# A change to a kernel

A Trainium2 kernel in Tile for eight cores. Each change is traced through the code before it is run; then its result is given, and at the end why.

## The inputs

From the reference program:

~~~python
kernel_name = 'mk_flamingo_gated_d1_seqx_r2_16b317'
~~~

The reference program's inputs, by name, type and shape, before any split over the cores:

~~~text
x: bfloat16 [16, 256, 1024]
ctx_1024: bfloat16 [16, 256, 512]
mask_Bx1x2048_ff1: bfloat16 [16, 1, 1024]
mask_Bx1x1024_ff1: bfloat16 [16, 1, 512]
g_xattn: bfloat16 [1]
g_ffn: bfloat16 [1]
L0_xattn_wq: bfloat16 [256, 256]
L0_xattn_bq: bfloat16 [256]
L0_xattn_wk: bfloat16 [256, 256]
L0_xattn_bk: bfloat16 [256]
L0_xattn_wv: bfloat16 [256, 256]
L0_xattn_bv: bfloat16 [256]
L0_xattn_wo: bfloat16 [256, 256]
L0_xattn_bo: bfloat16 [256]
L0_xattn_gamma: bfloat16 [256]
L0_xattn_beta: bfloat16 [256]
L0_ffn_w1: bfloat16 [1024, 1024]
L0_ffn_w3: bfloat16 [1024, 1024]
L0_ffn_w2: bfloat16 [1024, 1024]
L0_ffn_wr: bfloat16 [8, 1024]
~~~

## The kernel

This version passes the check below.

~~~python
import numpy as np
import ml_dtypes
import concourse.bass as bass
import concourse.tile as tile
from concourse import mybir
from concourse.libnrt import CoreAddress, get_dma_mask_from_physical, logical_to_physical_core_id
AF = mybir.ActivationFunctionType
ALU = mybir.AluOpType
AX = mybir.AxisListType
BF = mybir.dt.bfloat16
F32 = mybir.dt.float32
ENG = mybir.EngineType
EPS = 1e-5
CORES = ("core_a", "core_b", "hbm")
def input_shard_spec():
    return {
        "x": (CORES, None, None),
        "ctx_1024": (CORES, None, None),
        "mask_Bx1x2048_ff1": (CORES, None, None),
        "mask_Bx1x1024_ff1": (CORES, None, None),
        "L0_ffn_w1": (CORES, None),
        "L0_ffn_w3": (CORES, None),
        "L0_ffn_w2": (CORES, None),
    }
def _rank0_route(arm):
    lg = arm.logical
    base = lg - lg % 8
    phys = [logical_to_physical_core_id(base + q, arm.node_id_4) for q in range(8)]
    mine = get_dma_mask_from_physical(int(arm) % 128, phys[0])
    bits = {q: bin(get_dma_mask_from_physical(phys[q], phys[0])).count("1") for q in range(1, 8)}
    far = {q: int(n < 16) for q, n in bits.items()}
    tot = [sum(n for q, n in bits.items() if far[q] == f) for f in range(2)]
    ca = CoreAddress.from_physical(phys[0])
    return lg % 8, dict(pid=ca.pnc, routing_id=ca.rid, dma_engine_mask=mine), far, tot
def kernel(tc, ins, outs):
    nc = tc.nc
    out = outs[0]
    x, ctx = ins["x"], ins["ctx_1024"]
    mask, mcond = ins["mask_Bx1x2048_ff1"], ins["mask_Bx1x1024_ff1"]
    cen = (np.eye(256) - 1.0 / 256).reshape(2, 128, 256).transpose(1, 0, 2).reshape(128, 512)
    ident_d = nc.inline_tensor(np.eye(128).astype(ml_dtypes.bfloat16), name="identd")
    cen_d = nc.inline_tensor(cen.astype(ml_dtypes.bfloat16), name="cend")
    iota_d = nc.inline_tensor(np.tile(np.arange(8.0), (128, 1)).astype(np.float32), name="iotad")
    with (
        tc.tile_pool(name="per", bufs=1) as P,
        tc.tile_pool(name="wk", bufs=2) as K,
        tc.tile_pool(name="psm", bufs=2, space=bass.MemoryType.PSUM) as PSM,
        tc.tile_pool(name="psz", bufs=2, space=bass.MemoryType.PSUM) as PSZ,
        tc.tile_pool(name="psh", bufs=4, space=bass.MemoryType.PSUM) as PSH,
        tc.manual_schedule(),
    ):
        def pm(shape, dt, name):
            return PSM.tile(shape, dt, name=name, tag="m")
        def pz(shape, dt, name):
            return PSZ.tile(shape, dt, name=name, tag="z")
        def ph(shape, dt, name):
            return PSH.tile(shape, dt, name=name, tag="h")
        V, S, G_, T = nc.vector, nc.scalar, nc.gpsimd, nc.tensor
        S.preload_act_table_set("natural_log_exp_and_others")
        ctx_sb = P.tile([128, 2, 2, 512], BF, name="ctx_sb")
        x_sb = [P.tile([128, 2, 1024], BF, name=f"x_sb{b}", tag=f"xh{b}") for b in range(2)]
        wst = P.tile([128, 4, 2, 256], BF, name="wst")
        rows = P.tile([28, 128], BF, name="rows")
        mrow8 = P.tile([8, 128], BF, name="mrow8")
        ident_t = P.tile([128, 128], BF, name="ident_t")
        cen_t = P.tile([128, 512], BF, name="cen_t")
        iota_t = P.tile([128, 8], F32, name="iota_t")
        qkb = P.tile([128, 512], BF, name="qkb")
        maskr = P.tile([128, 2, 1024], BF, name="maskr")
        betar = P.tile([128, 256], BF, name="betar")
        gam = P.tile([128, 256], BF, name="gam")
        g2 = P.tile([128, 2], BF, name="g2")
        wnat = [K.tile([128, 1024], BF, name=f"wnat{i}", tag="wnat", bufs=2) for i in range(3)]
        wr_nat = P.tile([8, 1024], BF, name="wr_nat")
        ident = ident_t[:]
        cen_sb = cen_t[:].rearrange("p (c o) -> p c o", c=2)
        def wload(e, i, n):
            e.dma_start(out=wst[:, i], in_=ins["L0_xattn_" + n][:].rearrange("(oc p) c -> p oc c", p=128))
        def bload(e, dst, src):
            e.dma_start(out=dst, in_=src.rearrange("(cc p) t -> p cc t", p=128))
        def vload(e, dst, n):
            e.dma_start(out=dst, in_=ins["L0_xattn_" + n][:].rearrange("(a p) -> a p", p=128))
        wTs = [K.tile([128, 8, 128], BF, name=f"wTs{i}", tag="wTs", bufs=2) for i in range(3)]
        wTb = [P.tile([128, 8, 8, 128], BF, name=f"wTb{i}") for i in range(3)]
        recv = P.tile([128, 7, 2, 2, 2, 512], BF, name="recv")
        usend = P.tile([128, 2, 32], F32, name="usend")
        urecv = [P.tile([128, 8, 32], F32, name=f"urecv{h}") for h in range(2)]
        shared = [*[w[:] for w in wTb], recv[:], *[u[:] for u in urecv]]
        cm = tc.collective(replica_groups=[list(range(8))], shared_outs=shared, sems=13)
        cc_ = cm.__enter__()
        s_w, s_u, s_x = cc_.sems[0:3], cc_.sems[3:5], cc_.sems[5:13]
        zeros = P.tile([128, 512], BF, name="zeros")
        V.memset(zeros[:], 0.0)
        V.memset(qkb[:], 0.0)
        V.memset(betar[:], 0.0)
        V.memset(maskr[:], 0.0)
        wload(nc.sync, 0, "wq")
        wload(S, 1, "wk")
        nc.sync.dma_start(out=ident_t[:], in_=ident_d[:, :])
        S.dma_start(out=mrow8[:], in_=mcond[:].rearrange("b o (j p) -> (b o j) p", p=128))
        nc.sync.dma_start(out=wnat[0][:], in_=ins["L0_ffn_w1"][:, :])
        bload(nc.sync, ctx_sb[:, 0], ctx[0])
        G_.dma_start(out=g2[:, 0:1], in_=ins["g_xattn"][:].partition_broadcast(128))
        G_.dma_start(out=g2[:, 1:2], in_=ins["g_ffn"][:].partition_broadcast(128))
        G_.dma_start(out=qkb[0:1, 0:256], in_=ins["L0_xattn_bq"][:].unsqueeze(0))
        G_.dma_start(out=qkb[0:1, 256:512], in_=ins["L0_xattn_bk"][:].unsqueeze(0))
        G_.dma_start(out=betar[0:1, :], in_=ins["L0_xattn_beta"][:].unsqueeze(0))
        bload(nc.sync, x_sb[0][:], x[0])
        wload(nc.sync, 2, "wo")
        nc.sync.dma_start(out=cen_t[:], in_=cen_d[:, :])
        wload(nc.sync, 3, "wv")
        G_.dma_start(out=maskr[0:1], in_=mask[:].rearrange("b o t -> o b t"))
        G_.dma_start(out=gam[:], in_=ins["L0_xattn_gamma"][:].partition_broadcast(128))
        vload(G_, rows[0:2, :], "bv")
        vload(G_, rows[2:4, :], "bo")
        G_.dma_start(out=rows[4:20, :], in_=mask[:].rearrange("b o (j p) -> (b o j) p", p=128))
        bload(nc.sync, ctx_sb[:, 1], ctx[1])
        bload(nc.sync, x_sb[1][:], x[1])
        nc.sync.dma_start(out=wnat[1][:], in_=ins["L0_ffn_w3"][:, :])
        nc.sync.dma_start(out=wr_nat[:], in_=ins["L0_ffn_wr"][:, :])
        nc.sync.dma_start(out=iota_t[:], in_=iota_d[:, :])
        eps_t = P.tile([128, 1], F32, name="eps_t")
        V.memset(eps_t[:], EPS)
        nhalf = P.tile([128, 2], F32, name="nhalf")
        V.memset(nhalf[:], -0.5)
        none2 = P.tile([128, 2], F32, name="none2")
        V.memset(none2[:], -1.0)
        scr = P.tile([1, 4], F32, name="scr")
        ones = P.tile([128, 128], BF, name="ones")
        pb = [P.tile([128, 2, 128], BF, name=f"pb{b}") for b in range(2)]
        row0 = P.tile([128, 128], BF, name="row0")
        warm = ph([128, 512], F32, "warm")
        def fill(n):
            for _ in range(n):
                T.matmul(warm[:], lhsT=zeros[:, 0:128], rhs=zeros[:], start=True, stop=True)
        fill(9)
        wst6 = P.tile([128, 8, 6], F32, name="wst6")
        wmv = P.tile([128, 8, 2], F32, name="wmv")
        wrs = P.tile([128, 8], F32, name="wrs")
        wn = P.tile([128, 4, 2, 256], BF, name="wn")
        def rsqrt_act(dst, src, scale=1.0):
            S.activation(dst, src, AF.Ln, bias=eps_t[:], scale=scale)
            S.activation(dst, dst, AF.Exp, scale=-0.5)
        def wstats(i):
            for k in (2 * i, 2 * i + 1):
                V.bn_stats(wst6[:, k], wst[:, i, k % 2])
            for k in (2 * i, 2 * i + 1):
                V.bn_aggr(wmv[:, k], wst6[:, k])
        def wnorm(e, i):
            for k in (2 * i, 2 * i + 1):
                e.tensor_scalar(wn[:, i, k % 2], wst[:, i, k % 2], wmv[:, k, 0:1], wrs[:, k : k + 1], ALU.subtract, ALU.mult)
        wqkT = P.tile([128, 2, 512], BF, name="wqkT")
        woT = P.tile([128, 2, 256], BF, name="woT")
        mc = P.tile([128, 24], F32, name="mc")
        cols = P.tile([128, 4], BF, name="cols")
        wsum = P.tile([128, 1], F32, name="wsum")
        w1c = P.tile([128, 1024], BF, name="w1c")
        qk = [K.tile([128, 4, 512], BF, name=f"qk{b}", tag="qk", bufs=3) for b in range(2)]
        def qk_stage(b, j, e, pool=pm):
            q_ps = pool([128, 512], F32, "q_ps")
            for c in range(2):
                T.matmul(q_ps[:], lhsT=ctx_sb[:, b, c, j * 128 : j * 128 + 128], rhs=wqkT[:, c], start=(c == 0), stop=False)
            T.matmul(q_ps[:], lhsT=row0[:], rhs=qkb[:], start=False, stop=True)
            m = mc[:, b * 4 + j : b * 4 + j + 1]
            if e is S:
                S.activation(qk[b][:, j], q_ps[:], AF.Copy, scale=m)
            else:
                V.tensor_scalar(qk[b][:, j], q_ps[:], m, None, ALU.mult)
        def s_stage(b):
            s_ps = pm([128, 2, 32], F32, "s_ps")
            for g in range(2):
                for j in range(4):
                    for i in range(4):
                        h = g * 128 + i * 32
                        T.matmul(s_ps[32 * i : 32 * i + 32, g], lhsT=qk[b][:, j, h : h + 32], rhs=qk[b][:, j, 256 + h : 256 + h + 32], start=(j == 0), stop=(j == 3), tile_position=(0, 32 * i))
            return s_ps
        def s_exp(s_ps):
            mx = K.tile([128, 2], F32, name="mx")
            V.reduce_max(mx[:], s_ps[:], axis=AX.X)
            sm = K.tile([128, 2, 32], F32, name="sm")
            V.tensor_tensor(sm[:], s_ps[:], mx[:].unsqueeze(2).to_broadcast([128, 2, 32]), ALU.subtract)
            S.activation(sm[:], sm[:], AF.Exp, scale=1.0 / 90.0)
            return sm
        def s_fin(b, sm):
            se = K.tile([128, 2], F32, name="se")
            V.reduce_sum(se[:], sm[:], axis=AX.X)
            V.reciprocal(se[:], se[:])
            for i in range(4):
                sl = slice(32 * i, 32 * i + 32)
                V.tensor_tensor(pb[b][sl, :, 32 * i : 32 * i + 32], sm[sl], se[sl].unsqueeze(2).to_broadcast([32, 2, 32]), ALU.mult)
        xmv = [K.tile([128, 2, 2], F32, name=f"xmv{b}", tag="xmv") for b in range(2)]
        xr = [K.tile([128, 2], F32, name=f"xr{b}", tag="xr") for b in range(2)]
        xmu = [K.tile([128, 2, 2], BF, name=f"xmu{b}", tag="xmu") for b in range(2)]
        def xstat(b, c):
            xs6 = K.tile([128, 2, 6], F32, name="xs6")
            for h in range(2):
                V.bn_stats(xs6[:, h], x_sb[b][:, c, h * 512 : h * 512 + 512])
            V.bn_aggr(xmv[b][:, c], xs6[:])
        def xmean(b):
            G_.tensor_scalar(xmu[b][:, :, 0], xmv[b][:, :, 0], -1.0, None, ALU.mult)
            G_.tensor_tensor(xmu[b][:, :, 1], xmv[b][:, :, 0], xmu[b][:, :, 0], ALU.add)
            G_.tensor_scalar(xmu[b][:, :, 1], xmu[b][:, :, 1], -1.0, None, ALU.mult)
        def rsqrt_pool(dst, src, scale):
            G_.tensor_scalar(dst, src, scale, EPS, ALU.mult, ALU.add)
            G_.tensor_tensor(dst, dst, nhalf[:], ALU.pow)
        at = [K.tile([128, 2, 256], BF, name=f"at{b}", tag="at") for b in range(2)]
        mt = [K.tile([128, 2, 256], BF, name=f"mt{b}", tag="mt") for b in range(2)]
        brow = [K.tile([128, 256], BF, name=f"brow{b}", tag="brow") for b in range(2)]
        def a_stage(b):
            a_ps = pm([128, 2, 256], F32, "a_ps")
            for g in range(2):
                T.matmul(a_ps[:, g], lhsT=pb[b][:, g], rhs=woT[:, g], start=True, stop=True)
            if b == 0:
                S.copy(at[b][:], a_ps[:])
            else:
                S.copy(at[b][:], a_ps[:])
        def m_stage(b):
            m_ps = [pm([128, 256], F32, "m_ps") for c in range(2)]
            for c in range(2):
                for g in range(2):
                    T.matmul(m_ps[c][:], lhsT=wn[:, 3, g, c * 128 : c * 128 + 128], rhs=at[b][:, g], start=(g == 0), stop=False)
                T.matmul(m_ps[c][:], lhsT=ident, rhs=cen_sb[:, c], start=False, stop=True)
            V.tensor_scalar(mt[b][:, 0], m_ps[0][:], xr[b][:, 0:1], None, ALU.mult)
            S.activation(mt[b][:, 1], m_ps[1][:], AF.Copy, scale=xr[b][:, 1:2])
            b_ps = pz([1, 256], F32, "b_ps")
            for g in range(2):
                T.matmul(b_ps[:], lhsT=cols[:, g : g + 1], rhs=at[b][:, g], start=(g == 0), stop=False)
            for g in range(2):
                T.matmul(b_ps[:], lhsT=cols[:, 2 + g : 3 + g], rhs=cen_sb[:, g], start=False, stop=False)
            return b_ps
        def b_stage(b, b_ps):
            for g in range(2):
                for q in range(2):
                    T.matmul(b_ps[:], lhsT=xmu[b][:, g, q : q + 1], rhs=mt[b][:, g], start=False, stop=(g == 1 and q == 1))
            V.tensor_copy(brow[b][0:1, :], b_ps[:])
        xbT = [K.tile([128, 8, 256], BF, name=f"xbT{b}", tag="qk", bufs=3) for b in range(2)]
        xb_ps = {}
        def xb_mm(b, jj, pool):
            p = xb_ps[b, jj] = pool([128, 2, 256], F32, "xb_ps")
            for q in range(2):
                ts = slice((2 * jj + q) * 128, (2 * jj + q) * 128 + 128)
                for c in range(2):
                    T.matmul(p[:, q, c * 128 : c * 128 + 128], lhsT=x_sb[b][:, c, ts], rhs=ident, start=(q == 0 and c == 0), stop=False)
        def xb_bias(b, jj):
            for q in range(2):
                ts = slice((2 * jj + q) * 128, (2 * jj + q) * 128 + 128)
                T.matmul(xb_ps[b, jj][:, q], lhsT=maskr[:, b, ts], rhs=betar[:], start=False, stop=(q == 1))
        def xb_evac(b, jj, e):
            (S.copy if e is S else V.tensor_copy)(xbT[b][:, 2 * jj : 2 * jj + 2], xb_ps.pop((b, jj))[:])
        xT = P.tile([128, 2, 8, 256], BF, name="xT")
        z_ps = {}
        def z_mm(b, jj):
            p = pz([128, 2, 256], F32, "z_ps")
            z_ps[b, jj] = p
            for q in range(2):
                ts = slice((2 * jj + q) * 128, (2 * jj + q) * 128 + 128)
                for c in range(2):
                    T.matmul(p[:, q], lhsT=x_sb[b][:, c, ts], rhs=mt[b][:, c], start=(q == 0 and c == 0), stop=False)
        def z_bias(b, jj):
            T.matmul(z_ps[b, jj][:], lhsT=row0[:], rhs=brow[b][:].unsqueeze(1).to_broadcast([128, 2, 256]), start=False, stop=True)
        def z_sq(b, jj, act):
            p = z_ps[b, jj]
            ss = K.tile([128, 2], F32, name="ss")
            for q in range(2):
                junk = K.tile([128, 256], BF, name="junk")
                S.activation(junk[:], p[:, q], AF.Square, accum_out=ss[:, q : q + 1])
            rm = K.tile([128, 2], F32, name="rm")
            if act:
                rsqrt_act(rm[:], ss[:], scale=1.0 / 256)
            else:
                rsqrt_pool(rm[:], ss[:], 1.0 / 256)
            return rm
        def z_y(b, jj, rm, e):
            p = z_ps.pop((b, jj))
            V.tensor_tensor(rm[:], rm[:], mc[:, 8 + b * 8 + 2 * jj : 10 + b * 8 + 2 * jj], ALU.mult)
            y = K.tile([128, 2, 256], BF, name="y")
            for q in range(2):
                V.scalar_tensor_tensor(y[:, q], p[:, q], rm[:, q : q + 1], gbc[:], ALU.mult, ALU.mult)
                if e is G_:
                    G_.tensor_tensor(xT[:, b, 2 * jj + q], y[:, q], xbT[b][:, 2 * jj + q], ALU.add)
            if e is V:
                V.tensor_tensor(xT[:, b, 2 * jj : 2 * jj + 2], y[:], xbT[b][:, 2 * jj : 2 * jj + 2], ALU.add)
        def z_post(b, jj, act, e):
            z_y(b, jj, z_sq(b, jj, act), e)
        x1 = P.tile([128, 2, 2, 2, 512], BF, name="x1")
        n6 = [K.tile([128, 2, 2, 6], F32, name=f"n6{b}", tag="n6") for b in range(2)]
        nmv = [K.tile([128, 2, 2], F32, name=f"nmv{b}", tag="nmv") for b in range(2)]
        rr = [K.tile([128, 2], F32, name=f"rr{b}", tag="rr") for b in range(2)]
        def nat(b, th, e):
            p = pm([128, 2, 4, 128], BF, "n_ps")
            for c in range(2):
                for q in range(4):
                    T.transpose(p[:, c, q], xT[:, b, 4 * th + q, c * 128 : c * 128 + 128], ident)
            (S.copy if e is S else V.tensor_copy)(x1[:, b, th].rearrange("p c (q t) -> p c q t", q=4), p[:])
        def nat_bn(b, th):
            for c in range(2):
                V.bn_stats(n6[b][:, c, th], x1[:, b, th, c])
        def nat_rs(b):
            for c in range(2):
                V.bn_aggr(nmv[b][:, c], n6[b][:, c])
            rsqrt_pool(rr[b][:], nmv[b][:, :, 1], 1.0)
        h1 = [K.tile([128, 2, 1024], BF, name=f"h1_{b}", tag="h1") for b in range(2)]
        h2 = [P.tile([128, 2, 1024], BF, name=f"h2{b}", tag=f"xh{b}") for b in range(2)]
        G = P.tile([128, 4, 8], BF, name="G")
        wrT = P.tile([128, 8, 8], BF, name="wrT")
        wrs_bc = P.tile([128, 8], F32, name="wrs_bc")
        def wr_stage():
            p = pm([128, 8, 8], BF, "wr_ps")
            for k in range(8):
                T.transpose(p[:, k], wr_nat[:, k * 128 : k * 128 + 128], ident[0:8, 0:8])
            V.tensor_copy(wrT[:], p[:])
            p = pm([128, 8], F32, "wrs_ps")
            for k in range(8):
                T.matmul(p[:], lhsT=ones[:], rhs=wrT[:, k], start=(k == 0), stop=(k == 7))
            V.tensor_copy(wrs_bc[:], p[:])
        def gate(b):
            lg_ps = pm([128, 2, 8], F32, "lg_ps")
            for t in range(2):
                for k in range(8):
                    T.matmul(lg_ps[:, t], lhsT=xT[:, b, k, t * 128 : t * 128 + 128], rhs=wrT[:, k], start=(k == 0), stop=(k == 7))
            lgs = K.tile([128, 2, 8], F32, name="lgs")
            mx8 = K.tile([128, 2, 8], F32, name="mx8")
            ix8 = K.tile([128, 2, 8], mybir.dt.uint32, name="ix8")
            for t in range(2):
                V.tensor_scalar(lgs[:, t], wrs_bc[:], nmv[b][:, t, 0:1], None, ALU.mult)
            V.tensor_tensor(lgs[:], lg_ps[:], lgs[:], ALU.subtract)
            for t in range(2):
                V.max(mx8[:, t], lgs[:, t])
            for t in range(2):
                V.max_index(ix8[:, t], mx8[:, t], lgs[:, t])
            gt = K.tile([128, 2], F32, name="gt")
            V.tensor_tensor(gt[:], mx8[:, :, 0], mx8[:, :, 1], ALU.subtract)
            V.tensor_tensor(gt[:], gt[:], rr[b][:], ALU.mult)
            S.activation(gt[:], gt[:], AF.Tanh, scale=0.5)
            ixf = K.tile([128, 2, 2], F32, name="ixf")
            V.tensor_copy(ixf[:], ix8[:, :, 0:2])
            gg = K.tile([128, 2, 2], F32, name="gg")
            V.tensor_scalar(gg[:, 0], gt[:], 0.5, 0.5, ALU.mult, ALU.add)
            V.tensor_scalar(gg[:, 1], gt[:], -0.5, 0.5, ALU.mult, ALU.add)
            oh = K.tile([128, 2, 2, 8], F32, name="oh")
            for t in range(2):
                for q in range(2):
                    V.tensor_scalar(oh[:, q, t], iota_t[:], ixf[:, t, q : q + 1], gg[:, q, t : t + 1], ALU.is_equal, ALU.mult)
            V.tensor_tensor(G[:, 2 * b : 2 * b + 2], oh[:, 0], oh[:, 1], ALU.add)
        g1 = {}
        def g1_mm(b, t, half, ks):
            if ks[0] == 0:
                g1[b, t, half] = ph([128, 4, 128], F32, "g1_ps")
            p = g1[b, t, half]
            for k in ks:
                T.matmul(p[:], lhsT=xT[:, b, k, t * 128 : t * 128 + 128], rhs=wTb[0][:, half * 4 : half * 4 + 4, k], start=(k == 0), stop=(k == 7))
        def g1_silu(b, t, half):
            p = g1.pop((b, t, half))
            S.activation(h1[b][:, t, half * 512 : half * 512 + 512], p[:], AF.Silu, scale=rr[b][:, t : t + 1])
        hT = {}
        def h_T(b, t, pool):
            p = pool([128, 8, 128], BF, "hT_ps")
            for k in range(8):
                T.transpose(p[:, k], h1[b][:, t, k * 128 : k * 128 + 128], ident)
            hT[b, t] = K.tile([128, 8, 128], BF, name="hT")
            for q in range(2):
                V.tensor_copy(hT[b, t][:, 4 * q : 4 * q + 4], p[:, 4 * q : 4 * q + 4])
        def gemm2(b, t, half, mid=None):
            p = ph([128, 4, 128], F32, "g2_ps")
            for k in range(8):
                if k == 4 and mid is not None:
                    mid()
                T.matmul(p[:], lhsT=hT[b, t][:, k], rhs=wTb[1][:, half * 4 : half * 4 + 4, k], start=(k == 0), stop=(k == 7))
            S.activation(h2[b][:, t, half * 512 : half * 512 + 512], p[:], AF.Silu)
        winc = [0, 0, 0]
        def w_tr(i, src, e, pool):
            t_ps = pool([128, 8, 128], BF, "t_ps")
            for k in range(8):
                T.transpose(t_ps[:, k], src[:, k * 128 : k * 128 + 128], ident)
            e(wTs[i][:], t_ps[:])
            winc[i] = cc_.remote_dma_broadcast_einops(wTb[i][:], wTs[i][:], remote_sem=s_w[i], repeat="R p k d -> S p R k d")
        def w_wait(i):
            cc_.wait_inc(s_w[i], winc[i], acquire=[wTb[i][:]])
        def send_x1(b, th):
            for arm in tc.SwitchCoreId([ENG.Pool], n=128):
                r, route, far, tot = _rank0_route(arm)
                if r == 0:
                    G_.memset(scr[0:1, 0:1], 0.0)
                else:
                    cc_.remote_dma(recv[:, r - 1, b, th], x1[:, b, th], remote_sem=s_x[b * 4 + th * 2 + far[r]], **route)
            for arm in tc.SwitchCoreId([ENG.Pool], n=128):
                r, route, far, tot = _rank0_route(arm)
                if r == 0:
                    for f in range(2):
                        if tot[f]:
                            cc_.wait_inc(s_x[b * 4 + th * 2 + f], tot[f], acquire=[recv[:, q - 1, b, th] for q in range(1, 8) if far[q] == f])
                else:
                    G_.memset(scr[0:1, 1:2], 0.0)
        u_ps = {}
        def u_mm(half, t):
            if t == 0:
                u_ps[half] = pm([128, 4, 8], F32, "u_ps")
                T.matmul(u_ps[half][:], lhsT=zeros[0:1, 0:128], rhs=zeros[0:1, 0:32], start=True, stop=False)
            for kk in range(4):
                T.matmul(u_ps[half][:, kk], lhsT=h2[t // 2][:, t % 2, half * 512 + kk * 128 : half * 512 + kk * 128 + 128], rhs=G[:, t], start=False, stop=(t == 3 and kk == 3))
        def u_send(half):
            V.tensor_copy(usend[:, half], u_ps[half][:].rearrange("p k e -> p (k e)"))
            inc = cc_.remote_dma_broadcast_einops(urecv[half][:], usend[:, half], remote_sem=s_u[half], repeat="R p k -> S p R k")
            cc_.wait_inc(s_u[half], inc, acquire=[urecv[half][:]])
        wstats(0)
        rsqrt_act(wrs[:, 0:2], wmv[:, 0:2, 1])
        wstats(1)
        rsqrt_act(wrs[:, 2:4], wmv[:, 2:4, 1])
        S.activation(w1c[:], wnat[0][:], AF.Copy, scale=1.0 / 1024, accum_out=wsum[:])
        wqk_ps = [pm([128, 512], BF, "wqk_ps") for cc in range(2)]
        for i in range(2):
            wnorm(V, i)
            for oc in range(2):
                for cc in range(2):
                    T.transpose(wqk_ps[cc][:, i * 256 + oc * 128 : i * 256 + oc * 128 + 128], wn[:, i, oc, cc * 128 : cc * 128 + 128], ident)
        m8_ps = pz([128, 8], BF, "m8_ps")
        T.transpose(m8_ps[:], mrow8[:], ident[0:8, 0:8])
        fill(1)
        V.memset(row0[:], 0.0)
        V.memset(row0[0:1, :], 1.0)
        V.tensor_copy(wqkT[:, 0], wqk_ps[0][:])
        S.copy(wqkT[:, 1], wqk_ps[1][:])
        V.tensor_copy(mc[:, 0:8], m8_ps[:])
        V.tensor_scalar(w1c[:], wnat[0][:], wsum[:], None, ALU.subtract)
        th = P.tile([128, 2], F32, name="th")
        G_.tensor_scalar(th[:], g2[:], 2.0, 60.0, ALU.mult, ALU.min)
        qk_stage(0, 0, S)
        S.activation(th[:], th[:], AF.Exp)
        G_.tensor_scalar(th[:], th[:], 1.0, None, ALU.add)
        G_.tensor_tensor(th[:], th[:], none2[:], ALU.pow)
        G_.tensor_scalar(th[:], th[:], -2.0, 1.0, ALU.mult, ALU.add)
        G_.tensor_scalar(betar[0:1, :], betar[0:1, :], th[0:1, 0:1], None, ALU.mult)
        qk_stage(0, 1, S)
        xstat(0, 0)
        qk_stage(0, 2, S, pz)
        qk_stage(0, 3, S, pz)
        gbc = P.tile([128, 256], BF, name="gbc")
        G_.tensor_scalar(gbc[:], gam[:], th[:, 0:1], None, ALU.mult)
        wstats(2)
        wstats(3)
        V.memset(pb[0][:], 0.0)
        fill(1)
        s_ps = s_stage(0)
        rsqrt_act(wrs[:, 4:8], wmv[:, 4:8, 1])
        sm = s_exp(s_ps)
        w_tr(0, w1c, S.copy, ph)
        xb_mm(0, 0, ph)
        xb_mm(0, 1, ph)
        xb_mm(0, 2, ph)
        wnorm(V, 2)
        wnorm(G_, 3)
        s_fin(0, sm)
        woc_ps = pm([128, 2, 256], F32, "woc_ps")
        for dc in range(2):
            for oc in range(2):
                T.matmul(woc_ps[:, dc], lhsT=wn[:, 2, oc, dc * 128 : dc * 128 + 128], rhs=cen_sb[:, oc], start=(oc == 0), stop=(oc == 1))
        S.copy(woT[:], woc_ps[:])
        xb_bias(0, 0)
        xb_bias(0, 1)
        xb_bias(0, 2)
        G_.dma_start(out=wnat[2][:], in_=ins["L0_ffn_w2"][:, :])
        x1r = P.tile([128, 256], BF, name="x1r")
        G_.memset(x1r[:], 0.0)
        xstat(0, 1)
        a_stage(0)
        rsqrt_act(xr[0][:], xmv[0][:, :, 1])
        xmean(0)
        cols_ps = pm([128, 20], BF, "cols_ps")
        T.transpose(cols_ps[:], rows[0:20, :], ident[0:20, 0:20])
        V.tensor_copy(cols[:], cols_ps[:, 0:4])
        V.tensor_copy(mc[:, 8:24], cols_ps[:, 4:20])
        V.memset(brow[0][:], 0.0)
        V.memset(brow[1][:], 0.0)
        V.memset(pb[1][:], 0.0)
        V.memset(ones[:], 1.0)
        qk_stage(1, 0, S, pz)
        b_ps = m_stage(0)
        xb_evac(0, 0, S)
        xb_mm(0, 3, ph)
        xb_bias(0, 3)
        fill(1)
        b_stage(0, b_ps)
        z_mm(0, 0)
        z_mm(0, 1)
        z_bias(0, 0)
        z_bias(0, 1)
        rm = z_sq(0, 0, True)
        qk_stage(1, 1, V)
        w_tr(1, wnat[1], V.tensor_copy, pm)
        rm1 = z_sq(0, 1, True)
        qk_stage(1, 2, S)
        z_y(0, 0, rm, V)
        z_mm(0, 2)
        z_bias(0, 2)
        xb_evac(0, 1, S)
        qk_stage(1, 3, S)
        z_y(0, 1, rm1, G_)
        xb_evac(0, 2, S)
        rm = z_sq(0, 2, True)
        xb_evac(0, 3, S)
        w_wait(0)
        g1_mm(0, 0, 0, [0, 1])
        g1_mm(0, 0, 1, [0, 1])
        s_ps = s_stage(1)
        sm = s_exp(s_ps)
        z_mm(0, 3)
        z_bias(0, 3)
        z_y(0, 2, rm, G_)
        rm = z_sq(0, 3, True)
        s_fin(1, sm)
        g1_mm(0, 0, 0, [2, 3])
        g1_mm(0, 0, 1, [2, 3])
        a_stage(1)
        S.preload_act_table_set("silu_and_others")
        xstat(1, 0)
        z_y(0, 3, rm, V)
        xb_mm(1, 0, pz)
        xb_bias(1, 0)
        xb_evac(1, 0, S)
        nat(0, 0, S)
        send_x1(0, 0)
        xstat(1, 1)
        rsqrt_pool(xr[1][:], xmv[1][:, :, 1], 1.0)
        xmean(1)
        g1_mm(0, 0, 0, [4, 5])
        g1_mm(0, 0, 1, [4, 5])
        b_ps = m_stage(1)
        nat_bn(0, 0)
        g1_mm(0, 0, 0, [6, 7])
        g1_mm(0, 0, 1, [6, 7])
        nat(0, 1, S)
        nat_bn(0, 1)
        nat_rs(0)
        send_x1(0, 1)
        b_stage(1, b_ps)
        for j in range(4):
            nc.sync.dma_start(out=x1r[32 * j : 32 * j + 8, :], in_=x1[0:8, 0, j // 2, 0, 256 * (j % 2) : 256 * (j % 2) + 256])
        g1_mm(0, 1, 0, list(range(8)))
        z_mm(1, 0)
        z_bias(1, 0)
        rm = z_sq(1, 0, False)
        g1_silu(0, 0, 0)
        g1_silu(0, 0, 1)
        xb_mm(1, 1, pz)
        xb_bias(1, 1)
        xb_evac(1, 1, S)
        wr_stage()
        g1_mm(0, 1, 1, list(range(8)))
        z_y(1, 0, rm, V)
        w_wait(1)
        h_T(0, 0, ph)
        z_mm(1, 1)
        z_bias(1, 1)
        g1_silu(0, 1, 0)
        rm1 = z_sq(1, 1, False)
        g1_silu(0, 1, 1)
        xb_mm(1, 2, pm)
        xb_bias(1, 2)
        xb_evac(1, 2, V)
        gemm2(0, 0, 0)
        z_y(1, 1, rm1, V)
        h_T(0, 1, ph)
        z_mm(1, 2)
        z_bias(1, 2)
        rm = z_sq(1, 2, False)
        xb_mm(1, 3, pm)
        xb_bias(1, 3)
        xb_evac(1, 3, V)
        gemm2(0, 0, 1)
        w_tr(2, wnat[2], V.tensor_copy, pm)
        z_y(1, 2, rm, V)
        z_mm(1, 3)
        z_bias(1, 3)
        rm = z_sq(1, 3, False)
        nat(1, 0, S)
        nat_bn(1, 0)
        send_x1(1, 0)
        gemm2(0, 1, 0)
        z_y(1, 3, rm, V)
        gate(0)
        gemm2(0, 1, 1)
        nat(1, 1, S)
        nat_bn(1, 1)
        nat_rs(1)
        send_x1(1, 1)
        g1_mm(1, 0, 0, list(range(8)))
        g1_silu(1, 0, 0)
        g1_mm(1, 0, 1, list(range(8)))
        w_wait(2)
        g1_silu(1, 0, 1)
        g1_mm(1, 1, 0, list(range(8)))
        h_T(1, 0, pz)
        gate(1)
        g1_silu(1, 1, 0)
        g1_mm(1, 1, 1, list(range(8)))
        g1_silu(1, 1, 1)
        gemm2(1, 0, 0)
        h_T(1, 1, pz)
        gemm2(1, 0, 1)
        ub = P.tile([128, 2, 32], BF, name="ub")
        f_ps = pz([128, 256], F32, "f_ps")
        T.matmul(f_ps[:], lhsT=zeros[0:1, 0:128], rhs=zeros[0:1, 0:256], start=True, stop=False)
        def f_stage(half):
            with nc.allow_low_precision("bf16 operand of the last matmul"):
                V.reduce_sum(ub[:, half], urecv[half][:].rearrange("p r k -> p k r"), axis=AX.X)
            for kk in range(4):
                k = half * 4 + kk
                for j in range(4):
                    T.matmul(f_ps[32 * j : 32 * j + 8, :], lhsT=ub[:, half, kk * 8 : kk * 8 + 8], rhs=wTb[2][:, 2 * j : 2 * j + 2, k], start=False, stop=(k == 7), tile_position=(0, 32 * j))
        for t in range(3):
            u_mm(0, t)
        gemm2(1, 1, 0)
        for t in range(3):
            u_mm(1, t)
        def half0():
            u_mm(0, 3)
            u_send(0)
        gemm2(1, 1, 1, half0)
        u_mm(1, 3)
        u_send(1)
        f_stage(0)
        f_stage(1)
        cm.__exit__(None, None, None)
        fin = P.tile([128, 256], BF, name="fin")
        V.scalar_tensor_tensor(fin[:], f_ps[:], th[:, 1:2], x1r[:], ALU.mult, ALU.add)
        for arm in tc.SwitchCoreId([ENG.SP], n=128):
            if arm.logical % 8 == 0:
                far = _rank0_route(arm)[2]
                for b in range(2):
                    for th_ in range(2):
                        ts = slice(th_ * 512, th_ * 512 + 512)
                        for c in range(2):
                            lo = 8 if (b == 0 and c == 0) else 0
                            nc.sync.dma_start(out=out[b, c * 128 + lo : c * 128 + 128, ts], in_=x1[lo:128, b, th_, c])
                        for r in sorted(range(1, 8), key=lambda q: far[q]):
                            nc.sync.dma_start(out=out[2 * r + b][:, ts].rearrange("(c p) t -> p c t", p=128), in_=recv[:, r - 1, b, th_])
                for j in range(4):
                    nc.sync.dma_start(out=out[0, 0:8, 256 * j : 256 * j + 256], in_=fin[32 * j : 32 * j + 8, :])
~~~

## The check

Each version is built for the chip and then run in the instruction-level simulator with its race detector on. The run must end, and the outputs must be finite and agree with the reference within bounds. A version can fail by a data race, a semaphore race, a deadlock, NaN or inf, wrong values, a read of memory that it has not written, or a refusal by the build. The simulator fills memory that was never written with NaN and refuses most reads of bytes that still belong to an earlier tile. Tile gives a tile its slot at its first write; tiles of one tag take their slots in the order in which the code first writes them, while other ready work may be reordered; a deadlock over slots is found when the kernel is built.

## Change 1, to the kernel above

~~~diff
--- before.py
+++ after.py
@@ -100,10 +100,10 @@
         S.dma_start(out=mrow8[:], in_=mcond[:].rearrange("b o (j p) -> (b o j) p", p=128))
         nc.sync.dma_start(out=wnat[0][:], in_=ins["L0_ffn_w1"][:, :])
         bload(nc.sync, ctx_sb[:, 0], ctx[0])
+        G_.dma_start(out=qkb[0:1, 0:256], in_=ins["L0_xattn_bq"][:].unsqueeze(0))
+        G_.dma_start(out=qkb[0:1, 256:512], in_=ins["L0_xattn_bk"][:].unsqueeze(0))
         G_.dma_start(out=g2[:, 0:1], in_=ins["g_xattn"][:].partition_broadcast(128))
         G_.dma_start(out=g2[:, 1:2], in_=ins["g_ffn"][:].partition_broadcast(128))
-        G_.dma_start(out=qkb[0:1, 0:256], in_=ins["L0_xattn_bq"][:].unsqueeze(0))
-        G_.dma_start(out=qkb[0:1, 256:512], in_=ins["L0_xattn_bk"][:].unsqueeze(0))
         G_.dma_start(out=betar[0:1, :], in_=ins["L0_xattn_beta"][:].unsqueeze(0))
         bload(nc.sync, x_sb[0][:], x[0])
         wload(nc.sync, 2, "wo")
@@ -368,11 +368,13 @@
                 T.matmul(p[:], lhsT=hT[b, t][:, k], rhs=wTb[1][:, half * 4 : half * 4 + 4, k], start=(k == 0), stop=(k == 7))
             S.activation(h2[b][:, t, half * 512 : half * 512 + 512], p[:], AF.Silu)
         winc = [0, 0, 0]
-        def w_tr(i, src, e, pool):
-            t_ps = pool([128, 8, 128], BF, "t_ps")
+        w_ps = {}
+        def w_T(i, src, pool):
+            w_ps[i] = pool([128, 8, 128], BF, "t_ps")
             for k in range(8):
-                T.transpose(t_ps[:, k], src[:, k * 128 : k * 128 + 128], ident)
-            e(wTs[i][:], t_ps[:])
+                T.transpose(w_ps[i][:, k], src[:, k * 128 : k * 128 + 128], ident)
+        def w_send(i, e):
+            (S.copy if e is S else V.tensor_copy)(wTs[i][:], w_ps.pop(i)[:])
             winc[i] = cc_.remote_dma_broadcast_einops(wTb[i][:], wTs[i][:], remote_sem=s_w[i], repeat="R p k d -> S p R k d")
         def w_wait(i):
             cc_.wait_inc(s_w[i], winc[i], acquire=[wTb[i][:]])
@@ -425,133 +427,132 @@
         th = P.tile([128, 2], F32, name="th")
         G_.tensor_scalar(th[:], g2[:], 2.0, 60.0, ALU.mult, ALU.min)
         qk_stage(0, 0, S)
+        qk_stage(0, 1, S)
         S.activation(th[:], th[:], AF.Exp)
         G_.tensor_scalar(th[:], th[:], 1.0, None, ALU.add)
         G_.tensor_tensor(th[:], th[:], none2[:], ALU.pow)
         G_.tensor_scalar(th[:], th[:], -2.0, 1.0, ALU.mult, ALU.add)
         G_.tensor_scalar(betar[0:1, :], betar[0:1, :], th[0:1, 0:1], None, ALU.mult)
-        qk_stage(0, 1, S)
         xstat(0, 0)
         qk_stage(0, 2, S, pz)
-        qk_stage(0, 3, S, pz)
         gbc = P.tile([128, 256], BF, name="gbc")
         G_.tensor_scalar(gbc[:], gam[:], th[:, 0:1], None, ALU.mult)
         wstats(2)
+        qk_stage(0, 3, S, pz)
+        rsqrt_act(wrs[:, 4:6], wmv[:, 4:6, 1])
+        V.memset(pb[0][:], 0.0)
+        V.memset(brow[0][:], 0.0)
         wstats(3)
-        V.memset(pb[0][:], 0.0)
-        fill(1)
+        wnorm(V, 2)
         s_ps = s_stage(0)
-        rsqrt_act(wrs[:, 4:8], wmv[:, 4:8, 1])
+        rsqrt_act(wrs[:, 6:8], wmv[:, 6:8, 1])
         sm = s_exp(s_ps)
-        w_tr(0, w1c, S.copy, ph)
-        xb_mm(0, 0, ph)
-        xb_mm(0, 1, ph)
-        xb_mm(0, 2, ph)
-        wnorm(V, 2)
-        wnorm(G_, 3)
-        s_fin(0, sm)
+        wnorm(V, 3)
+        w_T(0, w1c, pz)
         woc_ps = pm([128, 2, 256], F32, "woc_ps")
         for dc in range(2):
             for oc in range(2):
                 T.matmul(woc_ps[:, dc], lhsT=wn[:, 2, oc, dc * 128 : dc * 128 + 128], rhs=cen_sb[:, oc], start=(oc == 0), stop=(oc == 1))
         S.copy(woT[:], woc_ps[:])
+        s_fin(0, sm)
+        xb_mm(0, 0, ph)
         xb_bias(0, 0)
+        xb_mm(0, 1, ph)
         xb_bias(0, 1)
-        xb_bias(0, 2)
+        w_send(0, S)
         G_.dma_start(out=wnat[2][:], in_=ins["L0_ffn_w2"][:, :])
         x1r = P.tile([128, 256], BF, name="x1r")
         G_.memset(x1r[:], 0.0)
         xstat(0, 1)
         a_stage(0)
-        rsqrt_act(xr[0][:], xmv[0][:, :, 1])
-        xmean(0)
         cols_ps = pm([128, 20], BF, "cols_ps")
         T.transpose(cols_ps[:], rows[0:20, :], ident[0:20, 0:20])
         V.tensor_copy(cols[:], cols_ps[:, 0:4])
         V.tensor_copy(mc[:, 8:24], cols_ps[:, 4:20])
-        V.memset(brow[0][:], 0.0)
+        rsqrt_act(xr[0][:], xmv[0][:, :, 1])
+        xmean(0)
+        xb_mm(0, 2, ph)
+        xb_bias(0, 2)
+        b_ps = m_stage(0)
+        xb_evac(0, 0, S)
+        xb_evac(0, 1, V)
+        b_stage(0, b_ps)
         V.memset(brow[1][:], 0.0)
         V.memset(pb[1][:], 0.0)
-        V.memset(ones[:], 1.0)
-        qk_stage(1, 0, S, pz)
-        b_ps = m_stage(0)
-        xb_evac(0, 0, S)
         xb_mm(0, 3, ph)
         xb_bias(0, 3)
-        fill(1)
-        b_stage(0, b_ps)
         z_mm(0, 0)
+        z_bias(0, 0)
         z_mm(0, 1)
-        z_bias(0, 0)
         z_bias(0, 1)
+        xb_evac(0, 2, S)
+        xstat(1, 0)
         rm = z_sq(0, 0, True)
+        qk_stage(1, 0, S)
+        rm1 = z_sq(0, 1, True)
+        z_y(0, 0, rm, V)
+        z_y(0, 1, rm1, V)
+        xb_evac(0, 3, S)
         qk_stage(1, 1, V)
-        w_tr(1, wnat[1], V.tensor_copy, pm)
-        rm1 = z_sq(0, 1, True)
-        qk_stage(1, 2, S)
-        z_y(0, 0, rm, V)
+        w_T(1, wnat[1], ph)
+        w_send(1, S)
         z_mm(0, 2)
         z_bias(0, 2)
-        xb_evac(0, 1, S)
-        qk_stage(1, 3, S)
-        z_y(0, 1, rm1, G_)
-        xb_evac(0, 2, S)
+        qk_stage(1, 2, S)
         rm = z_sq(0, 2, True)
-        xb_evac(0, 3, S)
         w_wait(0)
         g1_mm(0, 0, 0, [0, 1])
         g1_mm(0, 0, 1, [0, 1])
-        s_ps = s_stage(1)
-        sm = s_exp(s_ps)
         z_mm(0, 3)
         z_bias(0, 3)
-        z_y(0, 2, rm, G_)
-        rm = z_sq(0, 3, True)
-        s_fin(1, sm)
+        rm1 = z_sq(0, 3, True)
+        qk_stage(1, 3, S)
+        z_y(0, 2, rm, V)
         g1_mm(0, 0, 0, [2, 3])
         g1_mm(0, 0, 1, [2, 3])
+        z_y(0, 3, rm1, V)
+        s_ps = s_stage(1)
+        nat(0, 0, S)
+        sm = s_exp(s_ps)
+        S.preload_act_table_set("silu_and_others")
+        nat_bn(0, 0)
+        s_fin(1, sm)
+        g1_mm(0, 0, 0, [4, 5])
+        g1_mm(0, 0, 1, [4, 5])
+        send_x1(0, 0)
+        nat(0, 1, S)
+        g1_mm(0, 0, 0, [6, 7])
+        g1_mm(0, 0, 1, [6, 7])
+        nat_bn(0, 1)
+        nat_rs(0)
+        send_x1(0, 1)
         a_stage(1)
-        S.preload_act_table_set("silu_and_others")
-        xstat(1, 0)
-        z_y(0, 3, rm, V)
+        xstat(1, 1)
+        rsqrt_pool(xr[1][:], xmv[1][:, :, 1], 1.0)
+        xmean(1)
         xb_mm(1, 0, pz)
         xb_bias(1, 0)
         xb_evac(1, 0, S)
-        nat(0, 0, S)
-        send_x1(0, 0)
-        xstat(1, 1)
-        rsqrt_pool(xr[1][:], xmv[1][:, :, 1], 1.0)
-        xmean(1)
-        g1_mm(0, 0, 0, [4, 5])
-        g1_mm(0, 0, 1, [4, 5])
+        g1_mm(0, 1, 0, list(range(8)))
         b_ps = m_stage(1)
-        nat_bn(0, 0)
-        g1_mm(0, 0, 0, [6, 7])
-        g1_mm(0, 0, 1, [6, 7])
-        nat(0, 1, S)
-        nat_bn(0, 1)
-        nat_rs(0)
-        send_x1(0, 1)
-        b_stage(1, b_ps)
         for j in range(4):
             nc.sync.dma_start(out=x1r[32 * j : 32 * j + 8, :], in_=x1[0:8, 0, j // 2, 0, 256 * (j % 2) : 256 * (j % 2) + 256])
-        g1_mm(0, 1, 0, list(range(8)))
+        b_stage(1, b_ps)
+        xb_mm(1, 1, pz)
+        xb_bias(1, 1)
+        xb_evac(1, 1, S)
+        g1_silu(0, 0, 0)
+        g1_silu(0, 0, 1)
         z_mm(1, 0)
         z_bias(1, 0)
         rm = z_sq(1, 0, False)
-        g1_silu(0, 0, 0)
-        g1_silu(0, 0, 1)
-        xb_mm(1, 1, pz)
-        xb_bias(1, 1)
-        xb_evac(1, 1, S)
-        wr_stage()
         g1_mm(0, 1, 1, list(range(8)))
+        w_wait(1)
         z_y(1, 0, rm, V)
-        w_wait(1)
-        h_T(0, 0, ph)
+        h_T(0, 0, pm)
+        g1_silu(0, 1, 0)
         z_mm(1, 1)
         z_bias(1, 1)
-        g1_silu(0, 1, 0)
         rm1 = z_sq(1, 1, False)
         g1_silu(0, 1, 1)
         xb_mm(1, 2, pm)
@@ -567,16 +568,19 @@
         xb_bias(1, 3)
         xb_evac(1, 3, V)
         gemm2(0, 0, 1)
-        w_tr(2, wnat[2], V.tensor_copy, pm)
+        w_T(2, wnat[2], pm)
         z_y(1, 2, rm, V)
         z_mm(1, 3)
         z_bias(1, 3)
         rm = z_sq(1, 3, False)
+        w_send(2, V)
         nat(1, 0, S)
         nat_bn(1, 0)
         send_x1(1, 0)
         gemm2(0, 1, 0)
         z_y(1, 3, rm, V)
+        V.memset(ones[:], 1.0)
+        wr_stage()
         gate(0)
         gemm2(0, 1, 1)
         nat(1, 1, S)
@@ -634,5 +638,5 @@
                             nc.sync.dma_start(out=out[b, c * 128 + lo : c * 128 + 128, ts], in_=x1[lo:128, b, th_, c])
                         for r in sorted(range(1, 8), key=lambda q: far[q]):
                             nc.sync.dma_start(out=out[2 * r + b][:, ts].rearrange("(c p) t -> p c t", p=128), in_=recv[:, r - 1, b, th_])
-                for j in range(4):
-                    nc.sync.dma_start(out=out[0, 0:8, 256 * j : 256 * j + 256], in_=fin[32 * j : 32 * j + 8, :])
+        for j in range(4):
+            (nc.sync, S)[j % 2].dma_start(out=out[0, 0:8, 256 * j : 256 * j + 256], in_=fin[32 * j : 32 * j + 8, :])
~~~

### Trace

1. The diff, hunk by hunk.
 - Pool DMA order: the two `qkb` loads go ahead of the two `g2` loads.
 - `w_tr` becomes `w_T` (eight transposes into a PSUM tile held in `w_ps[i]`) and `w_send` (evacuation to `wTs[i]`, then the broadcast on `s_w[i]`).
 - Front: `wrs` is filled in two parts, 4:6 and 6:8; `wnorm` of 3 goes from Pool to Vector; the `brow[0]` memset moves up; two fills go.
 - Batch 0: `w_T(0)` moves from tag h to z; the `xb` evacuations are reordered, and `qk[1]` is now first written after `xbT[0]`; `qk_stage(1,0)` moves to tag m; `w_T(1)` moves to h; every `z_y` adds on Vector.
 - Middle: `nat(0,*)`, both `send_x1(0,*)`, `a_stage(1)` and the silu preload move; `h_T(0,0)` goes to m.
 - Later: `w_T(2)` and `w_send(2, V)` are separated; the `ones` memset and `wr_stage` move to just before `gate(0)`.
 - End: four `fin` stores leave the `SwitchCoreId` block and alternate between SP and Activation.

2. Names. All three `w_tr` calls are replaced: 0, 1 and 2 each have one `w_T` followed by one `w_send`. `w_ps.pop(i)` therefore finds its key, and `winc[i]` is set before `w_wait(i)`. Each `rm` or `rm1` passed to `z_y` comes from the matching `z_sq`.

3. Can `wnorm(V, 2)` read `wrs` too early? It needs columns 4 and 5. `rsqrt_act(wrs[:, 4:6], wmv[:, 4:6, 1])` is traced before it and `wstats(2)` before that. `wnorm(V, 3)` needs 6:8, written by `rsqrt_act(wrs[:, 6:8], ...)`, which follows `wstats(3)`. Operands are SBUF bf16 with fp32 [128,1] scalars, legal on Vector. Closed.

4. Tag z, two slots, run by hand. `m8_ps` is read into `mc`. `q_ps`(0,2) and (0,3) are read by Scalar. `w_T(0)` takes the slot of (0,2) and is freed by `w_send(0, S)`. `b_ps` takes the slot of (0,3). `z_ps`(0,0) takes the `w_T` slot; `z_ps`(0,1) needs `b_ps` gone, and `V.tensor_copy(brow[b][0:1, :], b_ps[:])` in `b_stage(0, b_ps)` precedes it. `z_mm(0, 2)` follows `z_y(0, 0)` and `z_y(0, 1)`; `z_mm(0, 3)` takes the other freed slot. Then `xb`(1,0) is evacuated, `b_ps`(1) opens, and `b_stage(1, b_ps)` comes before `xb_mm(1, 1, pz)`, which is evacuated at once. `z_mm(1,0)` and `z_mm(1,1)` fill both; `z_y(1, 0)` comes before `z_mm(1, 2)`. No request waits on a later reader.

5. Tag m, two slots. `wqk_ps` twice, `q_ps`(0,0), (0,1), `s_ps`, `woc_ps`, `a_ps`, `cols_ps`, then `m_ps` twice. At `m_stage(0)` `a_ps` was copied by Scalar and `cols_ps` by Vector. Then come four `q_ps` of batch 1 and `s_ps`(1). `nat(0, 0, S)` stands between `s_stage(1)` and `s_exp(s_ps)`: does it block? It uses the second slot and is copied out by Scalar itself. `nat(0, 1)` may need the `s_ps` slot, whose last reader is the subtraction in `s_exp`, already traced. Near the end `w_T(2)` holds one slot through `z_y`, `z_mm`, `z_bias` and `z_sq`, none of which uses m; `w_send(2, V)` frees it before `nat(1, 0)`. `wr_stage` and `lg_ps` then alternate freely.

6. Tag h, four slots. `warm` ends with the single remaining `fill(1)`. `xb`(0,0), (0,1), (0,2) take three; (0,3) takes the fourth or a freed one, since 0 and 1 are evacuated before it. All four are evacuated before `w_T(1, wnat[1], ph)`, which is freed at once by `w_send(1, S)`. `g1`(0,0,0), (0,0,1), (0,1,0), (0,1,1) need four at most, and the first two are released by `g1_silu` before (0,1,1). `gemm2(0,0,0)` and `h_T(0,1)` find slots. No cycle.

7. Tag `qk`, three SBUF slots. The first-write order was qk0, qk1, xbT0, xbT1 and is now qk0, xbT0, qk1, xbT1. The fourth, written by `xb_evac(1, 0, S)`, takes the slot of qk0, whose last reader is `s_stage(0)`. The sizes agree: 4 x 512 and 8 x 256 elements. Tags `rm`, `ss` and `y` have at most two live tiles at the pairs `z_sq(0,0)`/`z_sq(0,1)` and `z_sq(0,2)`/`z_sq(0,3)`. `xh0` passes to `h2[0]` at `gemm2(0,0,0)`, after all reads of `x_sb[0]`.

8. Moved memsets. `brow[0]`, `brow[1]`, `pb[0]` and `pb[1]` are zeroed before `b_stage` and `s_fin` write parts of them. `ones` is read only in `wr_stage`, one line after its memset; `wrT` and `wrs_bc` are read first by `gate(0)`, after that. `cols` and `mc[:, 8:24]` precede `m_stage(0)` and `z_y(0,0)`.

9. Reads of `xbT` and `xT`. Evacuations (0,0) and (0,1) precede `z_y(0,0)`; (0,2) and (0,3) precede `z_y(0,2)`. `g1_mm` with [0,1] needs `z_y(0,0)`; [2,3] needs (0,1); [4,5] and [6,7] need (0,2) and (0,3). `nat(0,0)` and `nat(0,1)` are likewise covered. The `x1r` DMAs follow `nat(0,1)`. `xr[1]` and `xmu[1]` precede `m_stage(1)` and `b_stage(1)`; `rr[0]` precedes `g1_silu(0,0,0)`.

10. PSUM accumulation. The Trainium skill's PSUM page says `first_mm` clears the bits of the whole bank on the quadrants written. `xb_mm` starts only at q=0, c=0 and later column ranges overwrite. The new interleavings are between separate tiles, and two live tiles never share a bank. `b_ps` stays open across `xb_evac` or `g1_mm`, which touch other banks. Its sum survives.

11. Can cores block one another? On rank 0 `send_x1(0,0)` holds Pool until the peers send. Peers need `w_wait(0)` at most, and `w_send(0)` and `w_send(1)` are traced earlier on every core. `w_send(2)` comes after `send_x1(0,1)`, while `w_wait(2)` stays after `send_x1(1,1)`. The semaphore totals `winc` and `tot` are unaltered.

12. Activation tables. The last `Exp` or `Ln` is in `s_exp` of batch 1, directly before `preload_act_table_set("silu_and_others")`; the later `z_sq(1, *, False)` uses Pool for its root. Closed.

13. The `fin` stores now run on every core. Is `out` one memory, so that eight cores race? The kernel routes all results over `recv` to rank 0, which alone wrote `out`; that points to a per-core tensor, though the allocation is not printed. On a peer, `fin`, `f_ps`, `th` and `x1r` are all written, so no unwritten bytes are read. On rank 0 the rows 0:8 are disjoint from `lo = 8` and from `out[2 * r + b]`. The dtype is bf16 as for `x1`, so SP and Activation need no cast.

14. Weighing. No slot request, read or wait lacks an earlier provider. The riskiest new accesses are the peers' stores to `out`, whose separateness rests on the rank-0 gathering through `recv`; the riskiest slot reuse, the same before the edit, is `xbT[1]` over `qk[0]`, closed by `s_stage(0)`. The forecast is a pass, with the stores on all cores as the remaining doubt.

Verdict before the run: it passes the check (chance of passing: 86 in 100).

### Result

The version passed the check.

## Why change 1 passed

A near version read memory that it had not written, or went out of bounds:

~~~text
concourse.bass_interp.WorkerFailure: Worker process crashed during simulation: 1 (exit code 1), 3 (exit code 1), 5 (exit code 1), 7 (exit code 1), 8 (exit code 1)
Worker 1 raised RuntimeError: Attempt to read data for sbuf tensor brow0_216 (id: 65) accessed memory that's partially uninitialized
(The other workers' errors are in this exception's `raised`, and on stderr.)
~~~

From that version to this one:

~~~diff
--- before.py
+++ after.py
@@ -442,4 +442,5 @@
         rsqrt_act(wrs[:, 4:6], wmv[:, 4:6, 1])
         V.memset(pb[0][:], 0.0)
+        V.memset(brow[0][:], 0.0)
         wstats(3)
         wnorm(V, 2)
~~~

One place where this reordering can break is `brow[0]`. `b_stage` ends with `V.tensor_copy(brow[b][0:1, :], b_ps[:])`, which fills partition 0 alone. `z_bias` then takes `brow[b][:].unsqueeze(1)` as its moving operand on all 128 partitions against `row0`. The zeros in `row0` outside partition 0 do not excuse the read, because by the check's rule never-written memory holds NaN and is refused.

In the kernel before the change `V.memset(brow[0][:], 0.0)` stood after the `mc[:, 8:24]` copy. The change removes it there and puts it before `wstats(3)`, still ahead of `b_stage(0, b_ps)` and `z_bias(0, 0)`.

The near version lacks just that line, so partitions 1 to 127 of `brow[0]` were unwritten. Its message names `brow0_216` as "partially uninitialized", which fits a tile with one row written; the reader is likely the `z_bias(0, 0)` matmul, which the message does not name. `brow[1]` keeps its memset.

The other large move, the `fin` stores on every core, ran clean. That the stores go to separate outputs follows from no printed line.

On a chip. No chip run of this version is shown, and a pass in the simulator leaves that open.

The trace in hindsight. The deciding item is in step 8: `brow[0]` is zeroed before `b_stage`. It does not name the 128-partition read in `z_bias`, which makes the memset necessary. Step 8 is also false in saying that `wrT` is read first by `gate(0)`: the matmuls with `ones` inside `wr_stage` read it before that, after the copy that fills it.

Step 10 is false where it has `b_ps` open across `g1_mm`: only evacuations (0,0) and (0,1) lie between `m_stage(0)` and `b_stage(0, b_ps)`; `g1_mm(0, 1, 0, ...)` precedes `m_stage(1)`, after which only four DMAs come.

Step 11 is false in "holds Pool until the peers send": `wait_inc` here only declares a count and holds no engine; later accesses of the acquired `recv` slices wait.

Step 13 guessed that `out` is per core, since its allocation is not printed. The result settles that no race is reported there in the simulator.

To carry over. When a memset is moved in a reordering, find the widest later read of that tile, here all 128 partitions of `brow[0]` where only one row is computed, and check that the memset still exists once, ahead of it.
